# A change to a kernel

A Trainium2 kernel in raw Bass. Each change is traced through the code before it is run; then its result is given, and at the end why.

## The inputs

From the reference program:

~~~python
kernel_name = 'mk_seq_preln_d2_jaxref_r8_9fd5c4'
~~~

The reference program's inputs, by name, type and shape:

~~~text
L0_attn_hidden_states: float32 [1, 1024, 256]
L0_attn_w_qkv: float32 [256, 8192]
L0_attn_w_z: float32 [256, 4096]
L0_attn_w_b: float32 [256, 32]
L0_attn_w_a: float32 [256, 32]
L0_attn_conv_w: float32 [8192, 4]
L0_attn_dt_bias: float32 [32]
L0_attn_A_log: float32 [32]
L0_attn_norm_gamma: float32 [128]
L0_attn_w_out: float32 [4096, 256]
L0_ffn_W1: float32 [512, 256]
L0_ffn_b1: float32 [512]
L0_ffn_W2: float32 [512, 512]
L0_ffn_b2: float32 [512]
L0_ffn_W3: float32 [256, 512]
L0_ffn_b3: float32 [256]
L1_attn_Wq: float32 [256, 256]
L1_attn_bq: float32 [256]
L1_attn_Wk: float32 [256, 256]
L1_attn_bk: float32 [256]
L1_attn_Wv: float32 [256, 256]
L1_attn_bv: float32 [256]
L1_attn_Wo: float32 [256, 256]
L1_attn_bo: float32 [256]
L1_ffn_w_norm: float32 [256]
L1_ffn_w_router: float32 [256, 32]
L1_ffn_w_gate: float32 [32, 256, 176]
L1_ffn_w_up: float32 [32, 256, 176]
L1_ffn_w_down: float32 [32, 176, 256]
L1_ffn_sw_gate: float32 [256, 704]
L1_ffn_sw_up: float32 [256, 704]
L1_ffn_sw_down: float32 [704, 256]
L1_ffn_w_shared_gate: float32 [256, 1]
~~~

## The kernel

This version passes the check below. Parts that the changes do not touch are left out, as marked.

~~~python
from contextlib import ExitStack
import concourse.bass as bass
from concourse import mybir
ALU = mybir.AluOpType
ACT = mybir.ActivationFunctionType
AX_X = mybir.AxisListType.X
F32 = mybir.dt.float32
U32 = mybir.dt.uint32
P = 128
T = 1024
D = 256
KD = D // P
# ... lines 13 to 28 left out
    def sem(self, name, stage=None):
# ... lines 30 to 40 left out
def bc_mid(ap, n):
    p, m = ap.shape
    return ap.unsqueeze(1).to_broadcast([p, n, m])
# ... lines 44 to 46 left out
def layernorm_transposed(nc, a, x, hT, ident, eps, prefetch=None, rms_weight=None, weight_ready=None, xn=None, x_loaded=(), ident_loaded=None):
# ... lines 48 to 61 left out
    with nc.Block() as block:
# ... lines 63 to 67 left out
        def _(dve):
# ... lines 69 to 80 left out
            for t in range(NT):
                dve.tensor_scalar(ln[:, t], x[:, t], mv[:, t, 0:1], rstd[:, t:t + 1], ALU.subtract, ALU.mult).then_inc(s_ln, 1)
            if rms:
                dve.tensor_tensor(rstd2[:], rstd[:], rstd[:], ALU.mult).then_inc(s_rstd, 1)
                dve.wait_ge(s_rstd, 2)
                dve.tensor_tensor(rstd2[:], rstd2[:], mv[:, :, 1], ALU.mult).then_inc(s_rstd, 1)
# ... lines 87 to 94 left out
                for t in range(NT):
                    dve.scalar_tensor_tensor(xn[:, t], ln[:, t], rstd2[:, t:t + 1], rms_weight[:], ALU.mult, ALU.mult).then_inc(s_xn, 1)
# ... lines 97 to 106 left out
        def _(act):
            act.wait_ge(s_spread, 1)
            act.activation(root[:], spread[:], ACT.Sqrt).then_inc(s_root, 1)
            if rms:
                act.wait_ge(s_spread, 2)
                act.activation(root[:], spread[:], ACT.Sqrt).then_inc(s_root, 1)
# ... lines 113 to 123 left out
HK = 16
HD = 2
C = NT
IT = C * HD
BLK = 32
# ... lines 129 to 132 left out
STEPS = range(HK + 2)
INVERT = range(0, HK)
AHEAD = range(0, HK - 1)
SCAN = range(1, HK + 1)
FINISH = range(2, HK + 2)
class Uses:
    def __init__(self, sem, names, steps, before=0):
        self.sem, self.names = sem, names if callable(names) else (lambda h: names)
# ... lines 141 to 145 left out
    def base(self, h):
        return self.start[h]
    def done(self, h, name):
        return self.start[h] + list(self.names(h)).index(name) + 1
    def end(self, h):
        return self.start[h + 1]
# ... lines 152 to 155 left out
PLAN = [
    [("z0", 0)],
    [("p0", None)],
    [("norm_q", 0), ("p1", None)],
    [("z1", 3)],
    [("k0", 1), ("k1", 2)],
    [("v0", 1), ("v1", 2), ("v2", 3)],
    [("decay0", 3), ("decay1", 0), ("decay2", 1), ("decay3", 2), ("p2", None)],
    [("attn0", 1), ("p3", None)],
    [("flip0", 0)],
    [("kk0", 1), ("kk1", 3), ("v3", 2)],
    [("y6a", 3), ("y6b", 0), ("z2", 2), ("p4", None)],
    [],
    [("u6a", 3), ("u6b", 0)],
    [("p5", None)],
    [("y7_0", 0)],
    [("z3", 1)],
    [("flip1", 2), ("attn1", 3), ("p6", None)],
    [("p7", None), ("flip2", 1)],
    [("y7_1", 2), ("u7_0", 0)],
    [("flip3", 3)],
    [("out0", 1)],
    [("out1", 3), ("u7_1", 2)],
# ... lines 179 to 187 stand in the diff
    if name.startswith("flip") or name.startswith("out"):
        return h in FINISH
# ... lines 190 to 199 stand in the diff
        first = {"w_in": a.sb("w_in", [P, KD, 4 * P]), "w_ba": a.sb("w_ba", [P, KD, 64]), "conv_w": a.sb("conv_w", [P, HK, 4, 4]),
                 "dt_bias": a.sb("dt_bias", [P, 32]), "A_log": a.sb("A_log", [P, 32]), "gamma": a.sb("gamma", [P, 1]),
                 "own_row": a.sb("own_row", [P, BLK // 2, BLK])}
        loaded = {n: a.sem(f"{n}_loaded") for n in list(first) + CONSTS}
        x_loaded = [a.sem(f"x{i}_loaded") for i in range(4)]
# ... lines 205 to 225 left out
def heads(nc, outer, a, x, hT, consts, d, first, loaded):
# ... lines 227 to 232 left out
    S = a.sb("S", [P, HD, P])
# ... lines 234 to 240 left out
    k_norm, q_norm = a.sb("k_norm", [P, C]), a.sb("q_norm", [P, C])
    q_rows = a.sb("q_rows", [P, C, BLK])
    k_root = a.sb("k_root", [P, C])
# ... lines 244 to 250 left out
    kneg = [a.sb(f"kneg{i}", [P, C, P]) for i in range(2)]
    A0 = a.sb("A0", [P, BLK, BLK])
# ... lines 253 to 257 left out
    cb = a.sb("cb", [P, BLK])
# ... lines 259 to 277 left out
    def parts(ap, sizes):
        ap, at, out = ap.rearrange("p a b -> p (a b)"), 0, []
# ... lines 280 to 284 left out
    tot, diff, beta_by_e, beta_t, cum_t, ones, neg_rate = parts(z[:], [HK * IT, HK * IT, HK * IT, 2 * P, 4 * P, P, 32])
# ... lines 286 to 288 left out
    beta_t = beta_t.rearrange("p (half t) -> p half t", half=2)
# ... lines 290 to 293 left out
    s_beta, s_turned, s_bt = a.sem("beta_regrouped"), a.sem("beta_turned"), a.sem("beta_turned_copied")
# ... lines 295 to 302 left out
    bank = [a.psum([P, 4, P]) for i in range(4)]
    bank_a = a.psum([P, 4, P])
    bank_b = a.psum([P, 4, P])
    pair = a.psum([P, T])
    first_pairs = [pair, a.psum_banks[:, 0:2].rearrange("p a b -> p (a b)"), a.psum_banks[:, 2:4].rearrange("p a b -> p (a b)"),
                   a.psum_banks[:, 4:6].rearrange("p a b -> p (a b)")]
    def per_head(sem, *names, before=0, steps=INVERT):
        return Uses(a.sem(sem), names, steps, before)
    full = [Uses(a.sem(f"bank{b}_full"), lambda h, b=b: bank_plan(h, b), STEPS) for b in range(4)]
    free = [Uses(a.sem(f"bank{b}_free"), lambda h, b=b: bank_plan(h, b), STEPS) for b in range(4)]
    a_names = ["tx0", "su0"] + [f"{n}{c}" for c in range(1, C) for n in ("ks", "tx", "su")][:-1]
    b_names = ["o0"] + [f"{n}{c}" for c in range(1, C) for n in ("qs", "o")]
    a_full, a_free = per_head("scan_a_full", *a_names, steps=SCAN), per_head("scan_a_free", *a_names, steps=SCAN)
    b_full, b_free = per_head("scan_b_full", *b_names, steps=SCAN), per_head("scan_b_free", *b_names, steps=SCAN)
    dt_ready = per_head("dt_ready", *[f"dt{c}" for c in range(C - 1)], steps=SCAN)
    og_ready = per_head("og_ready", *[f"og{c}" for c in range(C)], steps=SCAN)
    sq_ready = per_head("squares_summed", *[f"sq{c}{e}" for c in range(C) for e in range(HD)], steps=SCAN)
    pair_full = per_head("pair_full", "0", "1", "2", "3", before=4, steps=AHEAD)
    pair_base = per_head("pair_base_written", "0", "1", "2", "3", before=4, steps=AHEAD)
    conv_done = per_head("conv_tap_done", *[f"{j}{t}" for j in range(4) for t in range(3)], before=12, steps=AHEAD)
    w_in_ready = per_head("w_in_loaded", "w", steps=AHEAD)
    w_z_ready = per_head("w_z_loaded", "w", steps=SCAN)
    w_o_ready = per_head("w_o_loaded", "w", steps=FINISH)
    k_ready = per_head("keys_ready", "k", before=1, steps=AHEAD)
    act_ready = per_head("silu_ready", "q", "sq", "v0", "v1")
    k_norm_ready = per_head("key_norm_ready", "0", "1", "2", "3")
    k_root_ready = per_head("key_root_ready", "it")
    q_norm_ready = per_head("query_norm_ready", "it")
    q_root_ready = per_head("query_root_ready", "it")
    s_rows = [a.sem(f"gate_rows{i}_loaded") for i in range(2)]
    s_ones, s_limit = a.sem("rows_of_ones"), a.sem("limit_written")
    dm_ready = per_head("decay_masked", "0", "1", "2", "3")
    kd_stored = per_head("kk_blocks_stored", "0", "1", "2", "3")
    blk_loaded = per_head("kk_blocks_loaded", "0", "1", "2", "3")
    cb_step = per_head("block_scale_step", "nd", "rnd", "cb", "turned")
# ... lines 338 to 344 stand in the diff
    normed = Uses(a.sem("outputs_normalised"), ["0", "1", "2", "3"], FINISH)
    tail_pow = per_head("tail_pow", "it", steps=FINISH)
    s_const = a.sem("constants_ready")
    s_first_kk, s_first_kneg = (a.sem(n) for n in ("first_kk", "first_kneg"))
    def flat(ap):
        return ap.rearrange("p a b -> p (a b)")
    def wait(eng, use, value, times=1):
        if value > 0:
            eng.wait_ge(use.sem, value * times)
    with nc.Block() as block:
        @block.sync
        def _(sp):
            def weights(name, use, h, tile):
                sp.dma_start(tile[:], d[name][h]).then_inc(use.sem, 16)
            def store_key_blocks(h):
                wait(sp, blk_loaded, blk_loaded.base(h), 16)
                for b in range(NB):
# ... lines 362 to 368 stand in the diff
                                 kd.rearrange("c b i j -> (c b) (i j)")).then_inc(blk_loaded.sem, 16)
            def gate_rows(h):
                for sign, rows in enumerate([row_to, row_from]):
                    src = cum_rows[sign, IT * h:IT * (h + 1)].rearrange("(g s) t -> g s t", g=4)
                    sp.dma_start(rows[h % 2][sign:P:32], src).then_inc(s_rows[h % 2], 16)
            sp.wait_ge(s_bt, 1)
            sp.dma_start(beta_dram.rearrange("(half p) t -> p half t", p=P), beta_t).then_inc(s_bstore, 16)
            sp.wait_ge(s_first_kneg, 2)
            store_key_blocks(0)
            sp.wait_ge(s_bstore, 16)
            by_block = beta_dram.rearrange("(h e c) (b i) -> e (c b) h i", e=HD, c=C, i=BLK)
            for e in range(HD):
                for s in range(2):
                    p0 = 64 * s + 32 * e
                    sp.dma_start(beta_rows[p0:p0 + 32], by_block[e]).then_inc(s_bload, 16)
            load_key_blocks(0)
# ... lines 385 to 390 left out
            weights("w_o", w_o_ready, 0, w_o)
            sp.wait_ge(s_ones, 4)
            sp.wait_ge(s_cstore, 32)
            sp.wait_ge(loaded["before"], 16)
# ... lines 395 to 400 stand in the diff
                    sp.wait_ge(solve_step.sem, solve_step.end(h))
# ... lines 402 to 415 stand in the diff
                    weights("w_z", w_z_ready, h, w_z)
                if h + 2 < HK:
                    sp.wait_ge(full[BANK["decay3"]].sem, full[BANK["decay3"]].done(h, "decay3"))
                    gate_rows(h + 2)
                    sp.wait_ge(pair_full.sem, pair_full.done(h, "3"))
                    weights("w_in", w_in_ready, h + 2, w_in)
                if h in FINISH and h <= HK:
                    sp.wait_ge(full[BANK["out3"]].sem, full[BANK["out3"]].done(h, "out3"))
                    weights("w_o", w_o_ready, h - 1, w_o)
        @block.tensor
        def _(pe):
# ... lines 427 to 433 left out
            def key_products(out, u, keys):
                for j in range(4):
                    kc = keys[:, (4 * u + j) * P:(4 * u + j + 1) * P]
                    ins = pe.matmul(out[:, j], kc, kc, start=True, stop=True)
                return ins
            def norms(out, squares):
                tokens = squares[:].rearrange("p (c b i) -> p b c i", b=NB, i=BLK)
                for b in range(NB):
                    ins = pe.matmul(out[BLK * b:BLK * (b + 1), 0:C * BLK], ones_col[:], tokens[:, b], start=True, stop=True)
                return ins
            def last_y7(b, j, c, par):
                return pe.matmul(bank[b][64:128, j], kneg[par][0:64, c, 64:128], Xh[0:64, c:IT:C], start=True, stop=True)
            def last_u7(b, u, i, par):
                e, c = i // 4, 4 * u + i % 4
                return pe.matmul(flat(bank[b][:])[0:64, i * 64:(i + 1) * 64], Y7[64:128, c * HD + e], Uf[par][64:128, e * C + c, 64:128],
                                 start=True, stop=True)
            def scan_quantum(h, c, part):
                old, cs = (h - 1) % 2, slice(c * P, (c + 1) * P)
                if part == 0:
                    pe.wait_ge(a_free.sem, a_free.ahead(h, f"ks{c}"))
                    pe.matmul(flat(bank_a[:, 0:2]), kT[(h - 1) % 3][:, cs], flat(S[:]), start=True, stop=True).then_inc(a_full.sem, 1)
                    pe.wait_ge(b_free.sem, b_free.ahead(h, f"qs{c}"))
                    pe.matmul(flat(bank_b[:, 0:2]), qT[old][:, cs], flat(S[:]), start=True, stop=True).then_inc(b_full.sem, 1)
                elif part == 1:
                    if c % 4 == 0:
                        pe.wait_ge(uf_ready.sem, uf_ready.base(h) - 1 + c // 4)
                    wait(pe, a_free, a_free.ahead(h, f"tx{c}"))
# ... lines 461 to 464 left out
                else:
                    pe.wait_ge(a_free.sem, a_free.done(h, f"tx{c}"))
                    wait(pe, b_free, b_free.ahead(h, f"o{c}"))
                    for e in range(HD):
                        ins = pe.matmul(bank_b[:, e], At[old][:, c * HD + e], Dl[:, e], start=True, stop=True)
                    ins.then_inc(b_full.sem, 1)
                    if c < C - 1:
                        pe.wait_ge(dt_ready.sem, dt_ready.done(h, f"dt{c}"))
                        pe.matmul(flat(bank_a[:, 0:2]), k_tok[old][:, c], flat(Dt[:]), start=True, stop=True).then_inc(a_full.sem, 1)
            def product(h, name):
                u = int(name[-1]) if name[-1].isdigit() else 0
                par = h % 2
# ... lines 477 to 487 stand in the diff
                    pe.wait_ge(k_ready.sem, k_ready.base(h) - 1)
                elif name == "kk0":
                    pe.wait_ge(k_ready.sem, k_ready.done(h, "k"))
                elif name == "norm_q":
                    pe.wait_ge(act_ready.sem, act_ready.done(h, "sq"))
                elif name == "v0":
                    pe.wait_ge(act_ready.sem, act_ready.done(h, "v1"))
                elif name == "decay0":
                    pe.wait_ge(s_rows[par], 32 * (h // 2 + 1))
                    for g in range(1, 4):
                        more = free[BANK[f"decay{g}"]]
                        wait(pe, more, more.ahead(h, f"decay{g}"))
                elif name.startswith("flip"):
                    pe.wait_ge(normed.sem, normed.done(h, str(u)))
                elif name == "out0":
                    pe.wait_ge(w_o_ready.sem, w_o_ready.done(h, "w") * 16)
# ... lines 504 to 515 stand in the diff
                    pe.wait_ge(free[BANK["y7_0"]].sem, free[BANK["y7_0"]].done(h, "y7_0"))
                elif name == "u7_1":
                    pe.wait_ge(free[BANK["y7_1"]].sem, free[BANK["y7_1"]].done(h, "y7_1"))
                if name not in ("y6b", "u6b", "u7_0", "decay1", "decay2", "decay3"):
                    wait(pe, free[b], free[b].ahead(h, name))
                if name.startswith("z"):
                    for j in range(2):
                        c = 2 * u + j
                        for k in range(KD):
                            ins = pe.matmul(flat(bank[b][:, 2 * j:2 * j + 2]), hT[:, k, c * P:(c + 1) * P], w_z[:, k],
# ... lines 526 to 529 left out
                elif name == "decay0":
                    for s in range(4):
                        for g in range(4):
                            r, out = slice(32 * g, 32 * g + 2), bank[BANK[f"decay{g}"]]
                            ins = pe.matmul(out[:, s], row_from[par][r, s], row_to[par][r, s], start=True, stop=True)
                            if s == 3:
                                ins.then_inc(full[BANK[f"decay{g}"]].sem, 1)
                elif name.startswith("norm"):
                    norms(flat(bank[b][:]), y[1]).then_inc(full[b].sem, 1)
# ... lines 539 to 563 left out
                elif name == "y6a":
                    ba, bb = BANK["y6a"], BANK["y6b"]
                    for c in range(C):
                        at = slice(c * 64, (c + 1) * 64)
# ... lines 568 to 571 left out
                elif name == "u6a":
                    ba, bb = BANK["u6a"], BANK["u6b"]
                    first, second = flat(bank[ba][:]), flat(bank[bb][:])
                    for i in range(IT):
                        at, mine = slice(32 * i, 32 * i + 32), (i % C) * HD + i // C
# ... lines 577 to 603 left out
            acc = flat(bank_a[:]).rearrange("p (c n) -> p c n", c=C)
# ... lines 605 to 610 left out
            for u in range(2):
                key_products(pair[:, 512 * u:512 * u + 512].rearrange("p (a b) -> p a b", b=P), u, kT[0]).then_inc(s_first_kk, 1)
            pe.wait_ge(s_beta, 1)
            rows = beta_by_e.rearrange("p h e c -> p (h e c)")
            for half in range(2):
                ins = pe.transpose(bank_b[:, half], rows[:, half * P:(half + 1) * P], ident[:])
            ins.then_inc(s_turned, 1)
# ... lines 618 to 620 left out
            pe.matmul(flat(bank_a[:, 0:2]), upto[:], q(G_), start=True, stop=True).then_inc(s_cum, 1)
            pe.matmul(flat(bank_a[:, 2:4]), ones, q(G_), start=True, stop=True).then_inc(s_cum, 1)
            pe.wait_ge(s_v, 11)
            for half in range(2):
                ins = pe.transpose(bank_b[:, 2 + half], diff[:, half * P:(half + 1) * P], ident[:])
            ins.then_inc(s_cturned, 1)
# ... lines 627 to 633 stand in the diff
                    if h in SCAN:
                        scan_quantum(h, *QUANTA[k])
                    for name in row_of(h, k):
                        product(h, name)
        @block.scalar
        def _(act):
            def conv_base(j, head, out, fulls):
                act.wait_ge(pair_full.sem, fulls)
                act.activation(y[j][:], out, ACT.Copy, scale=conv_w[:, head, j, 3:4]).then_inc(pair_base.sem, 1)
            def keys(h, taps):
                act.wait_ge(conv_done.sem, taps)
                act.activation(kT[h % 3][:], y[0][:], ACT.Silu).then_inc(k_ready.sem, 1)
            def key_norms(h):
                act.wait_ge(cb_step.sem, cb_step.done(h, "turned"))
                wait(act, k_root_ready, k_root_ready.base(h))
                for b in range(NB):
                    r = slice(BLK * b, BLK * (b + 1))
                    act.activation(k_norm[r], nd_t[r, b:BLK:NB], ACT.Copy).then_inc(k_norm_ready.sem, 1)
            def scan_quantum(h, c, part):
                if part == 0:
                    act.wait_ge(b_full.sem, b_full.done(h, f"qs{c}"))
                    for e in range(HD):
                        i = c * HD + e
                        ins = act.activation(O1[:, e], bank_b[:, e], ACT.Copy, scale=coef[:, GAM, h - 1, i:i + 1])
# ... lines 658 to 667 left out
            def squares(h, c):
# ... lines 669 to 671 left out
                for e in range(HD):
                    wait(act, sq_ready, sq_ready.ahead(h, f"sq{c}{e}"))
                    act.activation(junk[:], og[(h - 1) % 2][:, c * HD + e], ACT.Square,
                                   accum_out=ms[:, c * HD + e:c * HD + e + 1]).then_inc(sq_ready.sem, 1)
            def evacuate(h, name):
                par, b = h % 2, BANK[name]
                u = int(name[-1]) if name[-1].isdigit() else 0
                if name.startswith("decay"):
                    act.wait_ge(free[b].sem, free[b].done(h, name))
# ... lines 681 to 683 left out
                if name.startswith("p"):
                    if u % 2:
                        j = u // 2
                        if j == 1:
                            act.wait_ge(full[BANK["norm_q"]].sem, full[BANK["norm_q"]].done(h, "norm_q"))
                        elif j >= 2:
                            act.wait_ge(full[BANK["v3"]].sem, full[BANK["v3"]].done(h, "v3"))
# ... lines 691 to 695 left out
                if name.startswith("z"):
                    if u == 0:
                        wait(act, og_ready, og_ready.base(h))
                    act.activation(z[:, 2 * u:2 * u + 2].rearrange("p a b -> p (a b)"), flat(bank[b][:]), ACT.Silu).then_inc(free[b].sem, 1)
                elif name.startswith("kk"):
                    act.activation(flat(kneg[1 - par][:, 4 * u:4 * u + 4]), flat(bank[b][:]), ACT.Copy, scale=-1.0).then_inc(free[b].sem, 1)
                elif name.startswith("flip"):
                    act.activation(flat(ogT[:, 4 * u:4 * u + 4]), flat(bank[b][:]), ACT.Copy, scale=gamma[:]).then_inc(free[b].sem, 1)
                elif name == "y6a":
                    act.activation(flat(Y6[32:64]), flat(bank[b][:])[32:64], ACT.Copy).then_inc(free[b].sem, 1)
                elif name == "y6b":
                    act.activation(flat(Y6[96:128]), flat(bank[b][:])[96:128], ACT.Copy).then_inc(free[b].sem, 1)
                elif name == "u6a":
                    mine = flat(bank[b][:]).rearrange("p (i n) -> p i n", n=BLK)
                    act.activation(Xh[32:64, :, 0:32], mine[32:64], ACT.Copy).then_inc(x10_ready.sem, 1)
                    act.activation(Uf[par][0:32, :, 32:64], mine[0:32], ACT.Copy).then_inc(free[b].sem, 1)
                elif name == "u6b":
                    mine = flat(bank[b][:]).rearrange("p (i n) -> p i n", n=BLK)
                    act.activation(Uf[par][64:96, :, 96:128], mine[64:96], ACT.Copy).then_inc(free[b].sem, 1)
                elif name.startswith("y7"):
                    act.activation(flat(Y7[64:128, 8 * u:8 * u + 8]), flat(bank[b][:])[64:128], ACT.Copy).then_inc(free[b].sem, 1)
                elif name.startswith("u7"):
                    mine = flat(bank[b][:]).rearrange("p (e c n) -> p e c n", e=HD, n=HALF)
                    dst = Uf[par][:].rearrange("p (e c) i -> p e c i", e=HD)
                    act.activation(dst[0:64, :, 4 * u:4 * u + 4, 64:128], mine[0:64], ACT.Copy).then_inc(free[b].sem, 1)
            def activations(h, k):
                if h in INVERT:
                    conv = conv_done.base(h)
                    if k == 0:
                        act.wait_ge(conv_done.sem, conv - 6)
                        wait(act, b_full, b_full.base(h))
                        act.activation(qT[h % 2][:], y[1][:], ACT.Silu).then_inc(act_ready.sem, 1)
                    elif k == 1:
                        act.wait_ge(act_ready.sem, act_ready.done(h, "q"))
                        act.activation(y[1][:], qT[h % 2][:], ACT.Square).then_inc(act_ready.sem, 1)
                    elif k in (2, 3):
# ... lines 732 to 741 stand in the diff
            act.wait_ge(loaded["conv_w"], 16)
            conv_base(0, 0, first_pairs[0], 1)
            keys(0, 3)
            act.wait_ge(s_v, 2)
# ... lines 746 to 757 stand in the diff
            act.activation(q(GAMC), tot, ACT.Exp).then_inc(s_a, 1)
            conv_base(3, 0, first_pairs[3], 4)
# ... lines 760 to 765 stand in the diff
                for k in range(NQUANTA):
                    if h in SCAN:
                        scan_quantum(h, *QUANTA[k])
                    for name in row_of(h, k):
                        evacuate(h, name)
# ... lines 771 to 774 left out
        def _(dve):
            def conv_tap(j, t, head, src, bases, before):
# ... lines 777 to 779 left out
                else:
                    dve.wait_ge(conv_done.sem, before)
                dve.scalar_tensor_tensor(y[j][:, shift:T], src[:, 0:T - shift], conv_w[:, head, j, t:t + 1], y[j][:, shift:T],
                                         ALU.mult, ALU.add).then_inc(conv_done.sem, 1)
            def scan_quantum(h, c, part):
                old, it = (h - 1) % 2, c * HD
                if part == 0:
                    dve.wait_ge(a_full.sem, a_full.done(h, f"ks{c}"))
                    for e in range(HD):
                        ins = dve.scalar_tensor_tensor(X[:, e], bank_a[:, e], coef[:, NGAM, h - 1, it + e:it + e + 1],
                                                       v_s[old][:, it + e], ALU.mult, ALU.add)
# ... lines 791 to 794 left out
                else:
# ... lines 796 to 798 left out
                    elif c < C - 1:
                        dve.wait_ge(a_full.sem, a_full.done(h, f"su{c}"))
                        for e in range(HD):
                            ins = dve.scalar_tensor_tensor(S[:, e], S[:, e], coef[:, GAMC, h - 1, it + e:it + e + 1],
                                                           bank_a[:, e], ALU.mult, ALU.add)
                        ins.then_inc(a_free.sem, 1)
                    if c % 2 == 0:
                        b = BANK[f"z{c // 2}"]
                        dve.wait_ge(free[b].sem, free[b].done(h, f"z{c // 2}"))
# ... lines 808 to 810 left out
                    if c == 0:
                        for k in range(4):
                            b = BANK[f"flip{k}"]
                            if h - 1 in FINISH:
                                dve.wait_ge(full[b].sem, full[b].done(h - 1, f"flip{k}"))
                        dve.tensor_copy(mine, bank_b[:, 0:2]).then_inc(b_free.sem, 1)
                    else:
                        dve.tensor_tensor(mine, bank_b[:, 0:2], O1[:], ALU.add).then_inc(b_free.sem, 1)
                    dve.wait_ge(b_free.sem, b_free.done(h, f"o{c}"))
                    dve.tensor_tensor(mine, mine, gate, ALU.mult).then_inc(og_ready.sem, 1)
            def block_scales(h):
                dve.wait_ge(blk_loaded.sem, blk_loaded.end(h) * 16)
                wait(dve, solve_step, solve_step.base(h))
                diag = flat(A0[:])[:, 0:BLK * BLK:BLK + 1]
                dve.tensor_scalar(nd[:], diag, -1.0, EPS, ALU.mult, ALU.add).then_inc(cb_step.sem, 1)
                dve.wait_ge(cb_step.sem, cb_step.done(h, "nd"))
                dve.reciprocal(rnd[:], nd[:]).then_inc(cb_step.sem, 1)
                dve.wait_ge(cb_step.sem, cb_step.done(h, "rnd"))
                dve.tensor_tensor(cb[:], rnd[:], beta_rows[:, h], ALU.mult).then_inc(cb_step.sem, 1)
                wait(dve, k_norm_ready, k_norm_ready.base(h))
# ... lines 831 to 837 stand in the diff
            def decay_inverse(h, u):
                b = BANK[f"u7_{u}"]
                dve.wait_ge(free[b].sem, free[b].done(h, f"u7_{u}"))
                part = Uf[h % 2][:].rearrange("p (e c) i -> p e c i", e=HD)[:, :, 4 * u:4 * u + 4]
                mine = Dm[:].rearrange("p (c e) i -> p e c i", e=HD)[:, :, 4 * u:4 * u + 4]
                dve.tensor_tensor(part, part, mine, ALU.mult).then_inc(uf_ready.sem, 1)
            def norm_factors(h):
                dve.wait_ge(tail_pow.sem, tail_pow.done(h, "it"))
                dve.tensor_tensor(fac[:].rearrange("p (c e) -> p c e", e=HD), rs[:].rearrange("p (c e) -> p c e", e=HD),
                                  bc_last(rqs[:], HD), ALU.mult).then_inc(tail_dve.sem, 1)
            def evacuate(h, name):
                par, b = h % 2, BANK[name]
                u = int(name[-1]) if name[-1].isdigit() else 0
                if name in ("k0", "k1"):
                    dve.wait_ge(full[b].sem, full[b].done(h, name))
                    dve.tensor_copy(flat(k_tok[par][:, 4 * u:4 * u + 4]), flat(bank[b][:])).then_inc(free[b].sem, 1)
                elif name == "norm_q":
                    dve.wait_ge(full[b].sem, full[b].done(h, name))
                    dve.transpose(flat(q_rows[:]), flat(bank[b][:])[:, 0:C * BLK]).then_inc(free[b].sem, 1)
                    dve.wait_ge(free[b].sem, free[b].done(h, name))
                    wait(dve, q_root_ready, q_root_ready.base(h))
                    dve.tensor_scalar(q_norm[:], q_rows[:, :, 0], EPS, None, ALU.add).then_inc(q_norm_ready.sem, 1)
                elif name.startswith("v"):
                    if u == 0:
                        dve.wait_ge(k_root_ready.sem, k_root_ready.end(h))
                    dve.wait_ge(full[b].sem, full[b].done(h, name))
                    dve.tensor_tensor(v_s[par][:, 4 * u:4 * u + 4].rearrange("p (c e) i -> p c (e i)", e=HD),
                                      bank[b][:].rearrange("p (c e) i -> p c (e i)", e=HD),
                                      bc_last(k_root[:, 2 * u:2 * u + 2], HD * P), ALU.mult).then_inc(free[b].sem, 1)
                elif name.startswith("out"):
                    dve.wait_ge(full[b].sem, full[b].done(h, name))
                    xs = flat(x[:, 2 * u:2 * u + 2])
                    dve.tensor_tensor(xs, xs, flat(bank[b][:]), ALU.add).then_inc(free[b].sem, 1)
                elif name.startswith("decay"):
                    dve.wait_ge(full[b].sem, full[b].done(h, name))
                    dve.tensor_tensor(Dm[:, 4 * u:4 * u + 4], bank[b][:], bc_mid(limit[:], 4), ALU.min).then_inc(free[b].sem, 1)
                elif name.startswith("attn"):
# ... lines 875 to 879 left out
                    ins.then_inc(free[b].sem, 1)
            def variance(h):
                dve.wait_ge(q_root_ready.sem, q_root_ready.done(h - 2, "it"))
                dve.tensor_scalar(rqs[:], q_root[h % 2][:], float(P) ** -0.5, None, ALU.mult).then_inc(tail_dve.sem, 1)
                dve.wait_ge(tail_dve.sem, tail_dve.done(h, "rqs"))
                dve.tensor_tensor(rq2[:], rqs[:], rqs[:], ALU.mult).then_inc(tail_dve.sem, 1)
                dve.wait_ge(tail_dve.sem, tail_dve.done(h, "rq2"))
                dve.wait_ge(sq_ready.sem, sq_ready.end(h - 1))
                dve.tensor_tensor(var[:].rearrange("p (c e) -> p c e", e=HD), ms[:].rearrange("p (c e) -> p c e", e=HD),
                                  bc_last(rq2[:], HD), ALU.mult).then_inc(tail_dve.sem, 1)
                dve.wait_ge(tail_dve.sem, tail_dve.done(h, "var0"))
                dve.tensor_scalar(var[:], var[:], 1.0 / P, EPS, ALU.mult, ALU.add).then_inc(tail_dve.sem, 1)
# ... lines 892 to 898 left out
            dve.tensor_copy(ba, flat(bank_a[:]).rearrange("p (c n) -> p c n", c=C)).then_inc(s_v, 1)
            dve.wait_ge(loaded["dt_bias"], 16)
            dve.wait_ge(s_v, 2)
            dve.tensor_tensor(y_g, ba[:, :, 32:64], bc_mid(first["dt_bias"][:], C), ALU.add).then_inc(s_v, 1)
            dve.wait_ge(s_v, 3)
            dve.scalar_tensor_tensor(ay, y_g, -1.0, y_g, ALU.mult, ALU.max).then_inc(s_v, 1)
            dve.wait_ge(s_a, 2)
            dve.tensor_scalar(e_b, e_b, 1.0, None, ALU.add).then_inc(s_v, 1)
            dve.wait_ge(s_v, 5)
            dve.reciprocal(q4(BETA), by_head(e_b)).then_inc(s_v, 1)
            dve.wait_ge(s_v, 6)
# ... lines 910 to 923 stand in the diff
            dve.wait_ge(s_cturned, 1)
            dve.tensor_copy(cum_t[:, 0], bank_b[:, 2:4]).then_inc(s_ct, 1)
            dve.tensor_scalar(cum_t[:, 1], bank_b[:, 2:4], -1.0, None, ALU.mult).then_inc(s_ct, 1)
# ... lines 927 to 932 stand in the diff
            first_convolution(2)
            first_convolution(3)
            dve.wait_ge(s_limit, 1)
            dve.wait_ge(s_a, 7)
            dve.wait_ge(s_v, 13)
            for h in STEPS:
                for k in range(NQUANTA):
                    if h in SCAN:
                        scan_quantum(h, *QUANTA[k])
                    if h in FINISH:
                        if k == AT["variance"]:
# ... lines 944 to 960 stand in the diff
        @block.gpsimd
        def _(pool):
            def normalize(h, u):
                if u == 0:
                    pool.wait_ge(tail_dve.sem, tail_dve.done(h, "fac"))
                mine = og[h % 2][:, 4 * u:4 * u + 4]
                pool.tensor_tensor(mine, mine, bc_last(fac[:, 4 * u:4 * u + 4], P), ALU.mult).then_inc(normed.sem, 1)
            def key_root(h):
                pool.wait_ge(k_norm_ready.sem, k_norm_ready.end(h))
# ... lines 970 to 977 stand in the diff
                    n, m = j // 2 + 1, BLK - 1 - j
                    pool.wait_ge(solve_step.sem, solve_step.ahead(h, f"m{j}"))
                    pool.tensor_tensor(tmp[:, 0:n, 0:m], bc_last(XT[:, 0:n, j], m), bc_mid(A0[:, j, j + 1:BLK], n),
                                       ALU.mult).then_inc(solve_step.sem, 1)
                    pool.wait_ge(solve_step.sem, solve_step.done(h, f"m{j}"))
                    pool.tensor_tensor(XT[:, 0:n, j + 1:BLK], XT[:, 0:n, j + 1:BLK], tmp[:, 0:n, 0:m], ALU.add).then_inc(solve_step.sem, 1)
# ... lines 984 to 994 left out
            pool.tensor_scalar(limit[:], upto[:], 1e30, -1e30, ALU.mult, ALU.add).then_inc(s_limit, 1)
# ... lines 996 to 998 left out
            for h in STEPS:
                if h in INVERT:
# ... lines 1001 to 1007 left out
                if h in AHEAD:
                    b = BANK["u6a"]
                    pool.wait_ge(full[b].sem, full[b].done(h, "u6a"))
# ... lines 1011 to 1013 left out
def perceptron(nc, x, hT, consts, d, load_experts):
    with ExitStack() as stack:
# ... lines 1016 to 1032 left out
        bank = [a.psum([P, 512]) for i in range(4)]
# ... lines 1034 to 1036 left out
        with nc.Block() as block:
# ... lines 1038 to 1070 left out
            def _(dve):
                dve.wait_ge(loaded["b3"], 16)
                dve.tensor_tensor(x[:], x[:], bc_mid(b3[:], NT), ALU.add).then_inc(s_bias, 1)
# ... lines 1074 to 1082 left out
def attention(nc, x, hT, consts, d, buf, sums, s_zeroed, s_sums):
    ident = consts["ident"]
    with ExitStack() as stack:
# ... lines 1086 to 1117 left out
        inverse = [a.sb(f"inverse{i}", [P, 2 * P]) for i in range(2)]
# ... lines 1119 to 1121 left out
        bank = [score[0][:, 0:512], score[1][:, 0:512], flip[0][:].rearrange("p a b -> p (a b)"), mix[0][:]]
# ... lines 1123 to 1125 left out
        with nc.Block() as block:
# ... lines 1127 to 1149 left out
            def _(act):
                act.wait_ge(loaded["bqk"], 16)
                act.wait_ge(s_bias, 1)
                for n, (w, f, half) in enumerate(qk_units):
                    act.wait_ge(s_full, n + 1)
                    bias = tiles["bqk"][:, 1, f:f + 1] if w else bq_half[:, f:f + 1]
                    act.activation(qkT[w][:, f, half * 512:(half + 1) * 512], bank[n % 4], ACT.Identity, bias=bias,
                                   scale=1.0 if w else -0.5).then_inc(s_qk, 1)
            @block.vector
            def _(dve):
                dve.wait_ge(loaded["bqk"], 16)
                dve.tensor_scalar(bq_half[:], tiles["bqk"][:, 0], -0.5, None, ALU.mult).then_inc(s_bias, 1)
                dve.wait_ge(loaded["bo"], 16)
                dve.tensor_tensor(x[:], x[:], bc_mid(tiles["bo"][:], NT), ALU.add).then_inc(s_bo, 1)
                dve.wait_ge(loaded["bv"], 16)
                for u in range(NT // 2):
                    dve.wait_ge(s_full, 8 + u + 1)
                    dve.tensor_tensor(v[:, 2 * u:2 * u + 2], bank[u].rearrange("p (a b) -> p a b", a=2),
                                      bc_mid(tiles["bv"][:], 2), ALU.add).then_inc(s_v, 1)
# ... lines 1169 to 1179 left out
        with nc.Block() as block:
# ... lines 1181 to 1256 left out
            def _(act):
# ... lines 1258 to 1265 left out
                def first_half(p, s):
# ... lines 1267 to 1270 left out
                    act.activation(probT[b % 2][s][:, 0:4, (p % 2) * P:(p % 2 + 1) * P], flip[0][:], ACT.Copy).then_inc(s_pt[0], 1)
                def rows_out(b):
                    act.wait_ge(s_rows, b + 1)
                    act.activation(inverse[b % 2][:], mix[1 - b % 2][:, 2 * P:4 * P], ACT.Copy).then_inc(s_rowsw, 1)
# ... lines 1275 to 1284 left out
            def _(dve):
# ... lines 1286 to 1296 left out
                def feats_out(b):
# ... lines 1298 to 1300 left out
                    dve.tensor_tensor(featsT[:, f, t * P:(t + 2) * P], mix[b % 2][:, 0:2 * P], inverse[b % 2][:],
                                      ALU.mult).then_inc(s_ftw, 1)
# ... lines 1303 to 1359 left out
def route_and_share(nc, a, x, hT, consts, rows, w_r, iota, token, loaded, sw_gu, sw_down, buf, s_zeroed):
    N = NT * TOPK
    before_, ones = consts["before"], a.sb("ones", [P, P])
# ... lines 1363 to 1375 left out
    row = a.sb("row", [P, N])
# ... lines 1377 to 1390 left out
    with nc.Block() as block:
# ... lines 1392 to 1431 left out
        def _(act):
            act.wait_ge(s_tops, 2 * NT + 1)
            act.activation(gate[:], lg[:, :, E], ACT.Exp, scale=-1.0).then_inc(s_e, 1)
# ... lines 1435 to 1443 left out
        def _(dve):
            def hidden(n):
# ... lines 1446 to 1449 left out
                dve.tensor_tensor(hsh[0:fn, f, half * 512:(half + 1) * 512], up[0:fn, n % 2], upp[n % 2][0:fn, :],
                                  ALU.mult).then_inc(s_hsh, 1)
# ... lines 1452 to 1464 left out
            dve.tensor_tensor(hot[:].rearrange("p t s e -> p (t s) e"), bc_last(idxf[:].rearrange("p t s -> p (t s)"), E),
                              bc_mid(iota[:], N), ALU.is_equal).then_inc(s_r, 1)
# ... lines 1467 to 1478 left out
            dve.tensor_tensor(rows[:, :, D:D + E], shift[:], bc_last(rsum[:], E), ALU.mult).then_inc(s_r, 1)
            dve.wait_ge(s_pos, 1)
            dve.tensor_tensor(prod[:], hot[:], pos_ps[:, :, 0:E].unsqueeze(2).to_broadcast([P, NT, TOPK, E]), ALU.mult).then_inc(s_r, 1)
# ... lines 1482 to 1486 left out
            dve.scalar_tensor_tensor(row[:], idxf[:].rearrange("p t s -> p (t s)"), float(CAP), pos[:], ALU.mult, ALU.add).then_inc(s_r, 1)
            dve.wait_ge(s_r, 14)
            dve.scalar_tensor_tensor(dest_f[:], valid[:], -SKIP, row[:], ALU.mult, ALU.add).then_inc(s_r, 1)
# ... lines 1490 to 1495 left out
            for u in range(NT // 2):
                dve.wait_ge(s_down, u + 1)
                for j in range(2):
                    t = 2 * u + j
                    dve.scalar_tensor_tensor(x[:, t], down[u % 2][:, j], gate[:, t:t + 1], x[:, t], ALU.mult, ALU.add).then_inc(s_add, 1)
# ... lines 1501 to 1515 left out
def experts(nc, a, x, consts, d, w_gu, gu_loaded, spare, spare_loaded, buf, sums, s_sums, out):
# ... lines 1517 to 1533 left out
    s_tb, s_bt, s_gb, s_sg, s_hh = (a.sem(n) for n in ("rows_flipped", "rowsT_written", "hidden_ready", "silu_written", "hidden_written"))
# ... lines 1535 to 1539 left out
    with nc.Block() as block:
# ... lines 1541 to 1584 left out
        def _(pe):
            def flip(e):
                pe.wait_ge(s_be[e % UB], 16 * (e // UB + 1))
                if e >= 2:
                    pe.wait_ge(s_bt, e - 1)
# ... lines 1590 to 1592 left out
            def hidden(e):
                pe.wait_ge(s_bt, e + 1)
# ... lines 1595 to 1629 left out
        def _(dve):
            def rows_out(e):
# ... lines 1632 to 1634 left out
                dve.tensor_copy(bT[e % UN][:], tb[e % 2][:, 0:KD]).then_inc(s_bt, 1)
            def hidden(e):
# ... lines 1637 to 1639 left out
                dve.tensor_tensor(hh[e % UN][:], sg[e % UN][:], gb[e % 2][:, FE:2 * FE], ALU.mult).then_inc(s_hh, 1)
            def places(e):
# ... lines 1642 to 1644 left out
                dve.tensor_scalar(empty[e % UN][:], number, 0.0, spare[:, 0:1], ALU.is_equal, ALU.mult).then_inc(s_empty, 1)
                dve.wait_ge(s_empty, e + 1)
                dve.scalar_tensor_tensor(place[e % UN][:], number, float(T), empty[e % UN][:], ALU.add, ALU.add).then_inc(s_place, 1)
            def y_out(e):
                dve.wait_ge(s_yb, e + 1)
                dve.tensor_scalar(ys[e % UN][:], yb[e % 2][:, 0:D], be[e % UB][:, D + e:D + e + 1], None, ALU.mult).then_inc(s_ys, 1)
# ... lines 1651 to 1670 left out
        def _(act):
# ... lines 1672 to 1676 left out
            def hT_out(e):
# ... lines 1678 to 1680 left out
                act.activation(hhT[e % UN][:], ht[e % 2][0:FH, 0:2], ACT.Copy).then_inc(s_hht, 1)
# ... lines 1682 to 1725 left out
def layouts(inp):
# ... lines 1727 to 1745 left out
    get = lambda n: np.asarray(inp[n])
# ... lines 1747 to 1778 left out
~~~

## The check

Each version is built for the chip and then run in the instruction-level simulator with its race detector on. The run must end, and the outputs must be finite and agree with the reference within bounds. A version can fail by a data race, a semaphore race, a deadlock, NaN or inf, wrong values, a read of memory that it has not written, or a refusal by the build. The simulator fills memory that was never written with NaN and refuses most reads of bytes that still belong to an earlier tile.

## Change 1, to the kernel above

~~~diff
--- before.py
+++ after.py
@@ -179,9 +179,15 @@
     [("out2", 0), ("out3", 1)],
 ]
 BANK = {name: b for row in PLAN for name, b in row}
+FIRST = [[(name, BANK[name]) for name in row.split()] for row in (
+    "k0", "p0 p1", "norm_q k1", "p2 p3", "v0 v1", "v2 kk0", "kk1 v3", "p4 p5", "decay0 decay1 decay2 decay3", "attn0",
+    "attn1", "p6 p7", "", "", "", "y6a y6b", "u6a u6b", "y7_0", "y7_1 u7_0", "u7_1", "", "", "")]
 TAPS = {3: [(0, 0), (0, 1)], 4: [(0, 2)], 8: [(1, 0)], 9: [(1, 1), (1, 2)], 14: [(2, 0)], 15: [(2, 1), (2, 2)], 18: [(3, 0)], 20: [(3, 1)], 21: [(3, 2)]}
 AT = {"variance": 0, "factors": 7, "turn": 9, "scales": 12, "keys": 3, "norms": 12}
+FIRST_TAPS = {1: [(0, 0), (0, 1), (0, 2)], 4: [(1, 0), (1, 1), (1, 2)], 9: [(2, 0), (2, 1), (2, 2)], 12: [(3, 0), (3, 1), (3, 2)]}
+FIRST_AT = {"turn": 14, "scales": 13, "keys": 2, "norms": 13}
 INVERSE = [19, 21]
+FIRST_INVERSE = [18, 19]
 def belongs(h, name):
     if name.startswith("z"):
         return h in SCAN
@@ -190,10 +196,14 @@
     if name.startswith("kk") or name.startswith("p"):
         return h in AHEAD
     return h in INVERT
+def plan(h):
+    return PLAN if h else FIRST
 def bank_plan(h, bank):
-    return [name for row in PLAN for name, b in row if b == bank and belongs(h, name)]
+    return [name for row in plan(h) for name, b in row if b == bank and belongs(h, name)]
 def row_of(h, k):
-    return [name for name, b in PLAN[k] if belongs(h, name)]
+    return [name for name, b in plan(h)[k] if belongs(h, name)]
+def at(h, what):
+    return (FIRST_AT if h == 0 else AT).get(what)
 def gated_delta(nc, x, hT, consts, d):
     with ExitStack() as stack:
         a = Alloc(nc, stack, "gdn")
@@ -338,7 +348,7 @@
     solve_step = per_head("solve_step", "scale", "init", *[f"{o}{j}" for j in range(BLK - 1) for o in "ma"])
     xd_stored = per_head("inverse_blocks_stored", "0", "1")
     u_loaded = per_head("inverse_blocks_loaded", "0", "1", "2", "3")
-    xh_ready = per_head("inverse_blocks_turned", "0", "1", "2")
+    xh_ready = per_head("inverse_blocks_turned", "0", "2", "1")
     x10_ready = per_head("x10_written", "it")
     uf_ready = per_head("inverse_decayed", "0", "1")
     tail_dve = Uses(a.sem("tail_vector"), ["rqs", "rq2", "var0", "var", "fac"], FINISH)
@@ -362,7 +372,8 @@
                     r = slice(BLK * b, BLK * (b + 1))
                     sp.dma_start(kd[:, b].rearrange("c i j -> i c j"), kneg[h % 2][r, :, r]).then_inc(kd_stored.sem, 16)
             def load_key_blocks(h):
-                wait(sp, xd_stored, xd_stored.base(h), 16)
+                if h > 1:
+                    sp.wait_ge(xd_stored.sem, xd_stored.base(h) * 16)
                 sp.wait_ge(kd_stored.sem, kd_stored.end(h) * 16)
                 for g in range(4):
                     sp.dma_start(A0[32 * g:32 * g + 32].rearrange("p i j -> p (i j)"),
@@ -395,6 +406,11 @@
             gate_rows(0)
             gate_rows(1)
             sp.wait_ge(s_const, 1)
+            def key_block_stores(h):
+                for name in ("kk0", "kk1"):
+                    sp.wait_ge(free[BANK[name]].sem, free[BANK[name]].done(h, name))
+                store_key_blocks(h + 1)
+            key_block_stores(0)
             for h in STEPS:
                 if h in INVERT:
                     wait(sp, a_full, a_full.base(h))
@@ -402,14 +418,14 @@
                     wait(sp, u_loaded, u_loaded.base(h), 16)
                     for s in range(2):
                         sp.dma_start(xd[:, :, :, s].rearrange("k b n i -> (k b) n i"), XT[64 * s:64 * s + 64]).then_inc(xd_stored.sem, 16)
+                    if h == 0:
+                        load_key_blocks(1)
                     sp.wait_ge(xd_stored.sem, xd_stored.end(h) * 16)
                     for b in range(NB):
                         r = slice(BLK * b, BLK * (b + 1))
                         sp.dma_start(Uf[h % 2][r, :, r], xd[:, b].rearrange("k n s i -> (n s) k i")).then_inc(u_loaded.sem, 16)
-                if h in AHEAD:
-                    for name in ("kk0", "kk1"):
-                        sp.wait_ge(free[BANK[name]].sem, free[BANK[name]].done(h, name))
-                    store_key_blocks(h + 1)
+                if h in AHEAD and h:
+                    key_block_stores(h)
                     load_key_blocks(h + 1)
                 if h in SCAN and h < HK:
                     sp.wait_ge(full[BANK["z3"]].sem, full[BANK["z3"]].done(h, "z3"))
@@ -477,11 +493,17 @@
                 if name.startswith("p"):
                     if u == 0:
                         pe.wait_ge(w_in_ready.sem, w_in_ready.done(h, "w") * 16)
-                    if u % 2 == 0:
+                    if h == 0 and u == 0:
+                        pe.wait_ge(conv_done.sem, 3)
+                    elif u % 2 == 0:
                         pe.wait_ge(conv_done.sem, conv_done.ahead(h, f"{u // 2}0"))
                     project(u, pair)
                     return
                 b = BANK[name]
+                if h == 0 and name == "k0":
+                    pe.wait_ge(conv_done.sem, 6)
+                elif h == 0 and name in ("norm_q", "k1"):
+                    pe.wait_ge(conv_done.sem, 9)
                 if name == "z0":
                     pe.wait_ge(w_z_ready.sem, w_z_ready.done(h, "w") * 16)
                 elif name == "k0":
@@ -504,12 +526,13 @@
                     for k in range(4):
                         pe.wait_ge(free[BANK[f"flip{k}"]].sem, free[BANK[f"flip{k}"]].done(h, f"flip{k}"))
                 elif name == "y6a":
-                    pe.wait_ge(xh_ready.sem, xh_ready.end(h))
+                    pe.wait_ge(xh_ready.sem, xh_ready.done(h, "2"))
                     pe.wait_ge(free[BANK["y6b"]].sem, free[BANK["y6b"]].ahead(h, "y6b"))
                 elif name == "u6a":
                     pe.wait_ge(free[BANK["u6b"]].sem, free[BANK["u6b"]].ahead(h, "u6b"))
                 elif name == "y7_0":
                     pe.wait_ge(x10_ready.sem, x10_ready.done(h, "it"))
+                    pe.wait_ge(xh_ready.sem, xh_ready.end(h))
                 elif name == "y7_1":
                     pe.wait_ge(free[BANK["u6b"]].sem, free[BANK["u6b"]].done(h, "u6b"))
                     wait(pe, free[BANK["u7_0"]], free[BANK["u7_0"]].ahead(h, "u7_0"))
@@ -627,7 +650,6 @@
             pe.wait_ge(s_ct, 2)
             first_projection(3)
             pe.wait_ge(s_const, 1)
-            pe.wait_ge(conv_done.sem, 12)
             pe.wait_ge(s_first_kneg, 2)
             for h in STEPS:
                 for k in range(NQUANTA):
@@ -732,10 +754,10 @@
                         act.wait_ge(conv_done.sem, conv - 3 * (3 - k))
                         act.activation(y[k][:], y[k][:], ACT.Silu).then_inc(act_ready.sem, 1)
                 if h in AHEAD:
-                    if k == AT["keys"]:
+                    if k == at(h, "keys"):
                         wait(act, a_full, a_full.base(h))
                         keys(h + 1, conv_done.done(h, "02"))
-                    if k == AT["norms"]:
+                    if k == at(h, "norms"):
                         key_norms(h + 1)
             act.wait_ge(loaded["A_log"], 16)
             act.activation(neg_rate, first["A_log"][:], ACT.Exp).then_inc(s_a, 1)
@@ -746,12 +768,12 @@
             act.activation(e_b, ba[:, :, 0:32], ACT.Exp, scale=-1.0).then_inc(s_a, 1)
             act.wait_ge(s_v, 4)
             act.activation(l1, ay, ACT.Exp, scale=-1.0).then_inc(s_a, 1)
+            for u in range(2):
+                act.wait_ge(s_first_kk, u + 1)
+                act.activation(flat(kneg[0][:, 4 * u:4 * u + 4]), pair[:, 512 * u:512 * u + 512], ACT.Copy, scale=-1.0).then_inc(s_first_kneg, 1)
             act.wait_ge(s_v, 7)
             act.activation(ay, l1, ACT.Ln).then_inc(s_a, 1)
             conv_base(1, 0, first_pairs[1], 2)
-            for u in range(2):
-                act.wait_ge(s_first_kk, u + 1)
-                act.activation(flat(kneg[0][:, 4 * u:4 * u + 4]), pair[:, 512 * u:512 * u + 512], ACT.Copy, scale=-1.0).then_inc(s_first_kneg, 1)
             conv_base(2, 0, first_pairs[2], 3)
             act.wait_ge(s_v, 11)
             act.activation(q(GAM), diff, ACT.Exp).then_inc(s_a, 1)
@@ -760,6 +782,8 @@
             act.wait_ge(s_v, 13)
             act.activation(q(TAIL), tot, ACT.Exp).then_inc(s_a, 1)
             key_norms(0)
+            act.wait_ge(k_norm_ready.sem, k_norm_ready.end(0))
+            act.activation(k_root[:], k_norm[:], ACT.Sqrt).then_inc(k_root_ready.sem, 1)
             act.wait_ge(loaded["gamma"], 16)
             act.wait_ge(s_a, 7)
             for h in STEPS:
@@ -831,7 +855,7 @@
                 dve.transpose(nd_t[:], nd[:]).then_inc(cb_step.sem, 1)
             def turn_blocks(h):
                 dve.wait_ge(u_loaded.sem, u_loaded.end(h) * 16)
-                for b in range(3):
+                for b in (0, 2, 1):
                     r = slice(BLK * b, BLK * (b + 1))
                     dst = Xh[r, :, 32:64] if b == 1 else Xh[r, :, 0:32]
                     dve.transpose(dst, Uf[h % 2][r, :, r]).then_inc(xh_ready.sem, 1)
@@ -910,14 +934,14 @@
             dve.tensor_copy(beta_by_e, q4(BETA).rearrange("p h c e -> p h e c")).then_inc(s_beta, 1)
             dve.wait_ge(s_a, 3)
             dve.tensor_scalar(l1, l1, 1.0, None, ALU.add).then_inc(s_v, 1)
+            dve.wait_ge(s_turned, 1)
+            dve.tensor_copy(beta_t, bank_b[:, 0:2]).then_inc(s_bt, 1)
             dve.wait_ge(s_a, 4)
             dve.scalar_tensor_tensor(soft, y_g, 0.0, ay, ALU.max, ALU.add).then_inc(s_v, 1)
             dve.wait_ge(s_v, 8)
             dve.scalar_tensor_tensor(g_c, soft, -1.0, bc_mid(neg_rate, C), ALU.mult, ALU.mult).then_inc(s_v, 1)
             dve.wait_ge(s_v, 9)
             dve.tensor_copy(q4(G_), by_head(g_c)).then_inc(s_v, 1)
-            dve.wait_ge(s_turned, 1)
-            dve.tensor_copy(beta_t, bank_b[:, 0:2]).then_inc(s_bt, 1)
             dve.wait_ge(s_cum, 2)
             dve.tensor_copy(tot, flat(bank_a[:, 2:4]))
             dve.tensor_copy(diff, flat(bank_a[:, 0:2])).then_inc(s_v, 1)
@@ -927,6 +951,8 @@
             first_convolution(1)
             dve.wait_ge(s_bload, 64)
             block_scales(0)
+            dve.wait_ge(cb_step.sem, cb_step.done(0, "cb"))
+            dve.tensor_tensor(A0[:], A0[:], bc_mid(cb[:], BLK), ALU.mult).then_inc(solve_step.sem, 1)
             dve.wait_ge(s_a, 6)
             dve.tensor_scalar(q(NGAM), q(GAM), -1.0, None, ALU.mult).then_inc(s_v, 1)
             dve.tensor_tensor(tot, tot, diff, ALU.subtract).then_inc(s_v, 1)
@@ -944,17 +970,18 @@
                             variance(h)
                         if k == AT["factors"]:
                             norm_factors(h)
-                    if k == AT["turn"] and h in INVERT:
+                    if h in INVERT and k == at(h, "turn"):
                         turn_blocks(h)
-                    if k == AT["scales"] and h in AHEAD:
+                    if h in AHEAD and k == at(h, "scales"):
                         block_scales(h + 1)
                     for name in row_of(h, k):
                         evacuate(h, name)
                     if h in AHEAD:
-                        for j, t in TAPS.get(k, ()):
+                        for j, t in (TAPS if h else FIRST_TAPS).get(k, ()):
                             conv_tap(j, t, h + 1, pair, pair_base.done(h, str(j)), conv_done.ahead(h, f"{j}{t}"))
-                    if k in INVERSE and h in INVERT:
-                        decay_inverse(h, INVERSE.index(k))
+                    inverse = INVERSE if h else FIRST_INVERSE
+                    if k in inverse and h in INVERT:
+                        decay_inverse(h, inverse.index(k))
             for u in range(4):
                 b = BANK[f"out{u}"]
                 dve.wait_ge(free[b].sem, free[b].done(HK + 1, f"out{u}"))
@@ -970,8 +997,9 @@
                 pool.tensor_tensor(k_root[:], k_norm[:], powers[:, 0:C], ALU.pow).then_inc(k_root_ready.sem, 1)
             def eliminate(h):
                 pool.wait_ge(cb_step.sem, cb_step.done(h, "cb"))
-                pool.tensor_tensor(A0[:], A0[:], bc_mid(cb[:], BLK), ALU.mult).then_inc(solve_step.sem, 1)
-                key_root(h)
+                if h:
+                    pool.tensor_tensor(A0[:], A0[:], bc_mid(cb[:], BLK), ALU.mult).then_inc(solve_step.sem, 1)
+                    key_root(h)
                 wait(pool, xd_stored, xd_stored.base(h), 16)
                 pool.tensor_tensor(XT[:], own_row[:], bc_mid(cb[:], BLK // 2), ALU.mult).then_inc(solve_step.sem, 1)
                 for j in range(BLK - 1):
~~~

### Trace

**Step 1. Hunks in order.**
- FIRST, FIRST_TAPS, FIRST_AT and FIRST_INVERSE give head 0 its own row order, with banks still taken from BANK.
- `plan(h)` feeds `bank_plan` and `row_of`, hence every `full`/`free` count; `at` picks row numbers.
- `xh_ready` order becomes 0, 2, 1.
- `load_key_blocks` changes its `xd_stored` wait. The head 1 stores move before the SP loop, and the head 1 load moves between the xd stores and the Uf loads.
- PE: new `conv_done` waits of 3, 6 and 9 replace the preamble wait of 12. y6a waits for "2", y7_0 for the end.
- ACT: `at` rows; the kneg[0] evacuation moves earlier; Sqrt writes `k_root` for head 0.
- DVE: turn order; `beta_t` copy moves earlier; A0 scaling for head 0; the `at`, tap and inverse rows.
- Pool: scaling and `key_root` only for h > 0.

**Step 2. Row count and bank sequences.** PLAN has 23 rows (z0 is 0, out2/out3 is 22). FIRST: k0 is 0, decay 8, p6/p7 11, three empty, y6 15, u6 16, y7_0 17, y7_1/u7_0 18, u7_1 19, three empty, so also 23. Head 0 per bank:
- bank 0: norm_q, decay1, y6b, u6b, y7_0, u7_0
- bank 1: k0, v0, kk0, decay2, attn0
- bank 2: k1, v1, v3, decay3, y7_1, u7_1
- bank 3: v2, kk1, decay0, attn1, y6a, u6a

PE and the evacuators walk the same `row_of`, so the counts agree. All 6, 5, 6 and 6 INVERT/AHEAD names appear. Head 1's z0 waits on bank 0 after u7_0.

**Step 3. Does dropping `pe.wait_ge(conv_done.sem, 12)` expose the first pairs?** `first_pairs[1]` is psum banks 0 and 1, `[2]` is 2 and 3, `[3]` is 4 and 5. The allocation order is bank[0..3], bank_a, bank_b, pair. Three taps each make 6 the end of pair 1 and 9 the end of pair 2; each tap follows its ACT base. k0 (bank 1) waits for 6; norm_q (bank 0) and k1 (bank 2) for 9. v2 in bank 3 comes later on the in-order PE. bank_a and bank_b are next written in head 1's scan, after p2 has waited for `conv_done.ahead(0,"10")` = 15. `pair` for p0 was last read by ACT into kneg[0], and `s_first_kneg` 2 is still waited for. No bank is reused early.

**Step 4. Head 0 tap cycle.** p0/p1 in row 1; ACT `conv_base` writes y[0]; DVE taps in row 1 reach 15. `keys(1, 15)` runs in ACT row 2. p2 waits for 15; p3's base waits for norm_q full (row 2). Taps in row 4 reach 18, and p4 (row 7) waits for 18. p5's base waits for v3 full (row 6), so y[2] and y[3] have been read. Taps in row 9 reach 21, p6 waits for 21, taps in row 12 reach 24. Head 1's q waits for 18, v0 for 21, v1 for 24. A cycle would need an engine's earlier row to wait on a later one, or waits that close on each other within one row. v0 in PE row 4 waits for ACT row 3's v1, behind p3, itself PE row 3. kk0 in row 5 needs `k_ready` 2 from ACT row 2. None points forward.

**Step 5. `k_root` on ACT.** nd is the squared norm plus EPS, and cb is beta / nd, so v must be scaled by the norm: sqrt(k_norm) fits. The values of `powers` are not printed. ACT waits for `k_norm_ready.end(0)` = 4, satisfying the warning that same-engine order alone does not make a result readable. DVE v0 waits for `k_root_ready.end(0)` = 1. `key_norms(1)` waits for the same 1 before overwriting k_norm. Pool's `key_root(1)` waits for `k_norm_ready` 8, which follows DVE's row 13, after v3 in row 6. Reuse of k_root is ordered.

**Step 6. A0 scaling split between DVE and Pool: can a wait be met by the wrong increment?** DVE waits for "cb", scales A0 and increments `solve_step`. Pool writes XT from cb and increments too. The two are unordered, but Pool's first wait is `solve_step.ahead(h, "m0")`, which is 2 with "scale" and "init" in front. Both are needed, and no printed wait asks for 1. `block_scales(1)` overwrites cb only after `solve_step.base(1)`, 2 + 62 = 64. Operands are SBUF float32 starting at partition 0, legal on DVE.

**Step 7. SP order.** Before the loop: free kk0 and kk1 of head 0, then `wait(sp, blk_loaded, blk_loaded.base(1), 16)` = 64, so kd has been read before it is overwritten. kk needs rows 0 to 6 only; the w_in load for head 1 must precede the loop, since the loop starts with h + 2 (lines left out). In the loop SP waits for `solve_step` 64, stores XT, and calls `load_key_blocks(1)`. The skipped `xd_stored` wait only protected A0 from the solve, and 64 closes that; `kd_stored` 128 is waited for. For h = 2, `xd_stored.base(2)` still implies that solve 1 ended. Pool's head 1 XT write waits for `xd_stored` 32. DVE row 13 (scales) needs the load, row 14 (turn) needs the Uf loads after it: matching orders.

**Step 8. Xh order.** Blocks 0 and 2 are counts 1 and 2. Y6 is kept on rows 32:64 and 96:128, so the inputs should be blocks 0 and 2; y6's matmul lines are left out. Block 1, Xh[32:64, :, 32:64], is first read by `last_y7` over Xh[0:64], behind `xh_ready.end(h)`. ACT's u6a writes Xh[32:64, :, 0:32] and Uf[0:32, :, 32:64], disjoint from DVE's transpose of block 1. Each count comes from DVE in order.

**Step 9. Decay, attention, inverse.** decay0 waits for free in all four banks (norm_q, kk0, v3, kk1). Attn follows in rows 9 and 10. `decay_inverse` in rows 18 and 19 waits for free u7_0 and u7_1, which ACT produces in those rows. Dm is next written in head 1 row 6 by DVE, behind DVE's `a_full` waits in head 1's scan.

**Step 10. Preamble moves.** `beta_t` reads bank_b[:, 0:2] after `s_turned`; PE's next bank_b write waits for `s_v` 11, later on DVE. Its counter is `s_bt`, so no `s_v` number shifts. `s_turned` needs `s_beta`, already issued by DVE. The kneg[0] evacuation waits for `s_first_kk`, whose printed input is kT[0], before ACT's Ln; PE needs no Ln for that in the printed lines. Parts of z are disjoint.

**Step 11. Weighing.** No fault stands. The riskiest new access is k0/norm_q/k1 into banks lately holding convolution pairs, closed by the waits for 6 and 9; next is the early A0 load, closed by `solve_step.end(0)`. Doubt remains in unprinted lines (y6 operands, Pool's tail). The forecast is a pass.

Verdict before the run: it passes the check (chance of passing: 83 in 100).

### Result

The version passed the check.

## Why change 1 passed

A near version failed with a data race:

~~~text
RaceCondition: Single-core race (core 0)
READ(heads_cb) without proper synchronization with prior op WRITE(heads_cb) which is DVE instruction #55, but this READ is only synchronized with DVE instructions through #54.
Prior Instruction I-9266 : DVE TensorTensor wait:S[heads_block_scale_step]>=2 out=[dt.float32@heads_cb_set:[[32, 128], [1, 32]]] in=[dt.float32@heads_rnd_set:[[32, 128], [1, 32]], dt.float32@heads_beta_rows_set:[[512, 128], [1, 32]]] op=AluOpType.mult  update:S[heads_block_scale_step]++1
[cut]
~~~

From that version to this one:

~~~diff
--- before.py
+++ after.py
@@ -952,4 +952,5 @@
             dve.wait_ge(s_bload, 64)
             block_scales(0)
+            dve.wait_ge(cb_step.sem, cb_step.done(0, "cb"))
             dve.tensor_tensor(A0[:], A0[:], bc_mid(cb[:], BLK), ALU.mult).then_inc(solve_step.sem, 1)
             dve.wait_ge(s_a, 6)
~~~

The place where a near version broke is head 0's scaling of `A0`, which moves from Pool to DVE. `block_scales(0)` writes `cb` on DVE with `dve.tensor_tensor(cb[:], rnd[:], beta_rows[:, h], ALU.mult)`, then issues `dve.transpose(nd_t[:], nd[:])`. Then DVE itself reads `bc_mid(cb[:], BLK)`.

What holds it is `dve.wait_ge(cb_step.sem, cb_step.done(0, "cb"))`. With names "nd", "rnd", "cb", "turned" that waits for 3, the increment of the `cb` write.

The near version differs only by that line. Its message names the `cb` write (DVE instruction #55, waiting for 2) and a READ synchronized only through #54. The reader is cut, but the wait for 2 places the write in head 0, and Pool's read of `cb` there waits for 3. The printed read left unguarded is the DVE scaling, just before which the versions differ.

The rule comes from the message: the checker asks for a synchronization even between a write and a read that are both on DVE. The Trainium skill's VectorE page agrees that the DRAIN does not make a same-engine read-after-write safe. It also says one intervening DVE op removed the stale read, and the transpose stands between here. Harm on a chip is therefore unclear, not run.

In the earlier kernel Pool scaled `A0` behind `pool.wait_ge(cb_step.sem, cb_step.done(h, "cb"))`; that wait still guards Pool's `XT` write.

The trace in hindsight. The forecast was right. Step 6 holds the deciding line, "DVE waits for "cb", scales A0", but uses it to count `solve_step`. It does not say that the wait orders DVE's read of `cb` after DVE's own write. Step 5 applied that same-engine rule to ACT's `k_norm` instead, and step 11 ranked the PSUM banks as the riskiest. So the reason was touched, not weighed.



Step 5 leaned on unprinted `powers`, step 7 on an unprinted w_in load, and step 8 on the left-out y6 matmul lines. The pass settles these three for the simulator only.

To carry over. When a raw Bass change moves an instruction onto the engine that produces its operand, check for a wait or an explicit drain that covers that producer's write, as the wait on its own increment does here; VectorE issue order does not replace it.
